# A change to a kernel

A Trainium2 kernel in Tile. Each change is traced through the code before it is run; then its result is given, and at the end why.

## The inputs

The reference program's inputs, by name, type and shape:

~~~text
x: float32 [4, 64, 128, 128]
L0_conv_in_proj_w: float32 [256, 64]
L0_conv_conv_w: float32 [128, 4]
L0_conv_conv_b: float32 [128]
L0_conv_x_proj_w: float32 [36, 128]
L0_conv_dt_proj_w: float32 [128, 4]
L0_conv_dt_proj_b: float32 [128]
L0_conv_A_log: float32 [128, 16]
L0_conv_D: float32 [128]
L0_conv_out_proj_w: float32 [64, 128]
L0_conv_proj_w: float32 [64, 64]
L0_conv_proj_b: float32 [64]
L0_conv_ln_g: float32 [64]
L0_conv_ln_b: float32 [64]
L1_conv_w1: float32 [8, 8, 8]
L1_conv_b1: float32 [8, 8]
L1_conv_w2: float32 [8, 8, 8]
L1_conv_b2: float32 [8, 8]
L2_conv_conv1_w: float32 [64, 64, 3, 3]
L2_conv_conv1_b: float32 [64]
L2_conv_bn1_g: float32 [64]
L2_conv_bn1_b: float32 [64]
L2_conv_bn1_m: float32 [64]
L2_conv_bn1_v: float32 [64]
L2_conv_conv2_w: float32 [64, 64, 3, 3]
L2_conv_conv2_b: float32 [64]
L2_conv_bn2_g: float32 [64]
L2_conv_bn2_b: float32 [64]
L2_conv_bn2_m: float32 [64]
L2_conv_bn2_v: float32 [64]
L2_conv_eca_w: float32 [1, 1, 3]
L3_conv_conv1_w: float32 [64, 64, 3, 3]
L3_conv_conv1_b: float32 [64]
L3_conv_conv2_w: float32 [64, 64, 3, 3]
L3_conv_conv2_b: float32 [64]
L3_conv_ln1_w: float32 [64]
L3_conv_ln1_b: float32 [64]
L3_conv_ln2_w: float32 [64]
L3_conv_ln2_b: float32 [64]
L3_conv_in_proj_w: float32 [256, 64]
L3_conv_conv1d_w: float32 [128, 1, 4]
L3_conv_conv1d_b: float32 [128]
L3_conv_x_proj_w: float32 [132, 128]
L3_conv_dt_proj_w: float32 [128, 4]
L3_conv_dt_proj_b: float32 [128]
L3_conv_A_log: float32 [128, 64]
L3_conv_D_param: float32 [128]
L3_conv_out_proj_w: float32 [64, 128]
L3_conv_fc1_w: float32 [256, 64]
L3_conv_fc1_b: float32 [256]
L3_conv_dw_w: float32 [256, 1, 3, 3]
L3_conv_dw_b: float32 [256]
L3_conv_fc2_w: float32 [64, 256]
L3_conv_fc2_b: float32 [64]
~~~

## The kernel

This version passes the check below. Parts that the changes do not touch are left out, as marked.

~~~python
import math
from contextlib import ExitStack
import numpy as np
import concourse.bass as bass
import concourse.tile as tile
from concourse import mybir
from concourse._compat import with_exitstack
F32 = mybir.dt.float32
AF = mybir.ActivationFunctionType
ALU = mybir.AluOpType
AX = mybir.AxisListType
PSUM = bass.MemoryType.PSUM
DRAM = bass.MemoryType.DRAM
P = 128
B, C, HH, WW = 4, 64, 128, 128
HW = HH * WW
TC = 1024
NH = TC // 512
DI = 128
# ... lines 20 to 25 stand in the diff
RTOL = 10.0 * 128 * 2.0 ** -23
LAMBD = 0.01
def _const_table():
    eye = np.eye(P)
    half = np.kron(np.eye(2), np.ones((C, C)))
    j2 = half / C
    c = np.arange(P)
    shift = [half * (c[:, None] - c[None, :] + 1 == k) for k in range(3)]
    p8, p16, p32 = np.arange(8), np.arange(16), np.arange(32)
    zak = np.kron(np.exp(-2j * np.pi * np.outer(p8, p8) / 8), np.eye(16))
    perm = np.kron(np.eye(8), np.eye(16)[(-p16) % 16])
    ang = 2 * np.pi * np.outer(p16, p16) / 16
    hart = np.kron(np.eye(8), np.cos(ang) + np.sin(ang))
    back = np.einsum(
        "pm,rn->prmn",
        np.exp(-2j * np.pi * np.outer(p8, p8) / 8) / np.sqrt(8.0),
        np.exp(-1j * ang),
    ).reshape(P, P) / (16.0 * np.sqrt(8.0))
    back = np.concatenate([back, back], axis=1)
    k32 = 2 * np.pi * np.outer(p32, p32) / 32
    cos, sin = np.tile(np.cos(k32), (4, 1)), np.tile(np.sin(k32), (4, 1))
    n, y = c[:, None] // SIZE, c[None, :] // SIZE
    dist = (SIZE * ((y - n) % NUM) + c[None, :] % SIZE - P / 2.0) ** 2
    side = np.arange(64, P + 1)[None, :]
    parts = {
        "eye": eye,
        "cent": eye - j2,
        "j2": j2,
        "neye": -eye,
        "sel": np.tile(np.eye(DD), (NQ, 1)),
# ... lines 56 to 72 left out
        "iarea": np.repeat(1.0 / (side * side), P, axis=0),
        "ones": np.ones((P, P)),
    }
    off, at = {}, 0
    for k, v in parts.items():
        off[k] = (at, at + v.shape[1])
# ... lines 79 to 84 stand in the diff
    def __init__(self, nc, pool, cst, upto=None):
        w = _OFF[upto][1] if upto else _CONST.shape[1]
        self.t = pool.tile([P, w], F32, name="cst")
        nc.sync.dma_start(self.t, cst[:, :w])
    def __getattr__(self, k):
        a, b = _OFF[k]
        return self.t[:, a:b]
def _dup(nc, pool, ap, name, eng=None):
    t = pool.tile([P, ap.shape[1]], F32, name=name)
    for h in range(2):
        (eng or nc.sync).dma_start(t[64 * h : 64 * (h + 1)], ap)
    return t
def _rstd(nc, out, in_, eps):
# ... lines 98 to 112 stand in the diff
            cw = cp.tile([P, DI], F32, name=f"cw{k}")
            for h in range(2):
                nc.sync.dma_start(
                    cw[64 * h : 64 * (h + 1)],
                    w["conv_wT"][2 * k + h : 2 * k + h + 1, :].to_broadcast([64, DI]),
                )
            nc.vector.tensor_mul(cw, wx, cw)
            self.taps.append(cw)
        self.wz = cp.tile([P, DI], F32, name="wz")
        nc.vector.memset(self.wz, 0.0)
        nc.sync.dma_start(self.wz[64:], w["in_wT"][:, DI:])
        self.wbc = cp.tile([P, 2 * nst], F32, name="wbc")
        nc.sync.dma_start(self.wbc, w["xp_bcT"])
        self.spread = {}
        for g in sorted({u[1] for u in units if u[0] == "D"}):
            s = self.spread[g] = cp.tile([P, P], F32, name=f"spread{g}")
            nc.vector.tensor_copy(
                s.rearrange("p (q e) -> p q e", q=NQ),
                self.wbc[:, NQ * g : NQ * (g + 1)].unsqueeze(2).to_broadcast([P, NQ, DD]),
            )
        xpd = cp.tile([4, DI], F32, name="xpd")
        nc.sync.dma_start(xpd, w["xp_dt"])
        dtw = cp.tile([4, DI], F32, name="dtw")
        nc.sync.dma_start(dtw, w["dt_wT"])
        pm = self.pm()
        nc.tensor.matmul(pm[:, :DI], xpd, dtw, start=True, stop=True)
        self.wdt = cp.tile([P, DI], F32, name="wdt")
        nc.vector.tensor_copy(self.wdt, pm[:, :DI])
        cols = {}
        for k in ("conv_b", "dt_b", "D"):
            cols[k] = cp.tile([P, 1], F32, name=f"col_{k}")
# ... lines 144 to 237 stand in the diff
            n = NQ * g + q
# ... lines 239 to 271 stand in the diff
            c["no"] = i
            mine = [{"c": c, "kind": u[0], "g": u[1], "js": u[2:] or tuple(range(ND))} for u in self.units]
            for k, u in enumerate(mine):
                later = {j for v in mine[k + 1 :] for j in v["js"]}
                u |= {"hc": {}, "first": k == 0, "stop": set(u["js"]) - later, "end": k + 1 == len(mine)}
                u["at"] = len(its)
                its += [(u, j) for j in u["js"]]
                u["last"] = len(its) - 1
            us += mine
# ... lines 281 to 287 stand in the diff
            if u["kind"] == "D":
                last_mul[u["c"]["no"], j] = u["at"]
        upto = [0.0]
        for u, _ in its:
# ... lines 292 to 300 stand in the diff
                    break
                row = ND * c["no"] + j
                if k == "dl":
                    free = row < 5 or nexp > last_exp[divmod(row - 5, ND)]
                else:
# ... lines 306 to 351 stand in the diff
                if not todo:
                    if nmul == len(groups) or groups[nmul]["c"]["no"] > ready:
                        break
                    if nmul > 1 and groups[nmul - 2]["last"] > i:
                        break
                    v = groups[nmul]
                    v["bxT"], todo, one = self._scaled(v["c"], v["g"])
                    nmul += 1
# ... lines 360 to 374 stand in the diff
                hs, das.pop(i), bxs.pop(i), 0.0 if u["c"].get("reset") else st, ALU.mult, ALU.add
            )
            nc.gpsimd.tensor_copy(st, hs[:, TC - 1 : TC])
# ... lines 378 to 425 stand in the diff
    pw = cp.tile([64, 64], F32, name="pw")
    nc.sync.dma_start(pw, w["proj_w"])
    ow = cp.tile([64, DI], F32, name="ow")
    nc.sync.dma_start(ow, w["out_w"])
    pb = cp.tile([64, 1], F32, name="pb")
    nc.sync.dma_start(pb, w["proj_b"])
    pm = m.pm()
    nc.tensor.matmul(pm[:64, :64], pw, K.cent[:64, :64], start=True, stop=True)
    m1 = cp.tile([64, 64], F32, name="m1")
    nc.vector.tensor_copy(m1, pm[:64, :64])
    pm = m.pm()
    nc.tensor.matmul(pm[:, :64], ow, m1, start=True, stop=True)
    woT = cp.tile([P, 64], F32, name="woT")
    nc.vector.tensor_copy(woT, pm[:, :64])
    cent2 = cp.tile([64, P], F32, name="cent2")
    for h in range(2):
        nc.vector.tensor_copy(cent2[:, 64 * h : 64 * (h + 1)], K.cent[:64, :64])
    pm = m.pm()
    nc.tensor.matmul(pm[:, :1], cent2, pb, start=True, stop=True)
    ob = cp.tile([P, 1], F32, name="ob")
    nc.vector.tensor_copy(ob, pm[:, :1])
# ... lines 447 to 456 stand in the diff
        for h, back in ((0, 3), (1, 2)):
            rows = S[64 * h : 64 * (h + 1)]
            lead = min(back, max(0, back - t0))
            if lead:
                if b:
                    nc.sync.dma_start(rows[:, :lead], x[b - 1, :, HW - lead :])
                else:
                    nc.gpsimd.memset(rows[:, :lead], 0.0)
            nc.sync.dma_start(rows[:, lead:], x[b, :, t0 - back + lead : t0 - back + TC + 2])
# ... lines 466 to 502 stand in the diff
    R = 32
    with tc.tile_pool(name="sob", bufs=2) as sp, tc.tile_pool(name="sobc", bufs=1) as sc, tc.tile_pool(
        name="sobp", bufs=1, space=PSUM
    ) as pp:
        best = sc.tile([P, B, HH // R], F32, name="best")
        for b in range(B):
            img = x1[b].rearrange("c (h r w) -> (c h) r w", h=2, w=C)
            for k in range(HH // R):
                r0 = k * R
                X = sp.tile([P, R + 2, C + 2], F32, name="X", tag="X")
                lo, hi = max(r0 - 1, 0), min(r0 + R + 1, HH)
                at = lo - (r0 - 1)
                nc.gpsimd.memset(X[:, :, 0:1], 0.0)
                nc.gpsimd.memset(X[:, :, C + 1 : C + 2], 0.0)
                if at:
                    nc.gpsimd.memset(X[:, 0:1, :], 0.0)
                if hi < r0 + R + 1:
                    nc.gpsimd.memset(X[:, R + 1 : R + 2, :], 0.0)
                nc.sync.dma_start(X[:, at : at + hi - lo, 1 : C + 1], img[:, lo:hi, :])
                up, mid, dn = X[:, 0:R, :], X[:, 1 : R + 1, :], X[:, 2 : R + 2, :]
                v = sp.tile([P, R, C + 2], F32, name="v", tag="v")
                nc.gpsimd.tensor_add(v, up, dn)
                nc.vector.scalar_tensor_tensor(v, mid, 2.0, v, ALU.mult, ALU.add)
# ... lines 526 to 531 left out
                nc.vector.scalar_tensor_tensor(gy, d[:, :, 1 : C + 1], 2.0, gy, ALU.mult, ALU.add)
# ... lines 533 to 545 left out
def _dual_window(tc, K, lm, nscale, r4):
    nc = tc.nc
    with ExitStack() as ctx:
        cp = ctx.enter_context(tc.tile_pool(name="dw", bufs=1))
        ip = ctx.enter_context(tc.tile_pool(name="dwi", bufs=2))
# ... lines 551 to 557 left out
        nc.scalar.activation(win, K.kcol, AF.Exp, scale=nscale)
# ... lines 559 to 575 left out
        nc.tensor.matmul(pr, K.perm, ph, start=True, stop=True)
# ... lines 577 to 604 left out
        tr = col("tr", 2)
# ... lines 606 to 610 left out
        nc.tensor.matmul(pt, K.ones, tr, start=True, stop=True)
# ... lines 612 to 621 left out
        X = ip.tile([P, 2, P], F32, name="X", tag="X")
# ... lines 623 to 625 left out
        for _ in range(NS_SIGN):
# ... lines 627 to 635 left out
            X = ip.tile([P, 2, P], F32, name="X", tag="X")
# ... lines 637 to 644 left out
        A = cp.tile([P, P], F32, name="A")
        nc.vector.scalar_tensor_tensor(A, pk[:, 0, :], 0.5, qi, ALU.mult, ALU.add)
        X = A
        for _ in range(NS_INV):
# ... lines 649 to 655 left out
            X = ip.tile([P, P], F32, name="Xi", tag="Xi")
# ... lines 657 to 661 left out
        nc.tensor.matmul(pu, X, c, start=True, stop=True)
# ... lines 663 to 676 left out
def layer1(ctx, tc, K, w, x1, x2):
# ... lines 678 to 682 left out
    nc.scalar.activation(lm, mg, AF.Ln, scale=20.0 / (HH * WW))
    nscale = cp.tile([P, 1], F32, name="nscale")
    nc.scalar.activation(nscale, lm, AF.Exp, scale=0.5)
# ... lines 686 to 704 left out
    nc.scalar.activation(hmf, K.dist, AF.Exp, scale=nscale)
# ... lines 706 to 725 left out
    xp = ctx.enter_context(tc.tile_pool(name="l1x", bufs=2))
    wp = ctx.enter_context(tc.tile_pool(name="l1w", bufs=1))
    pa = ctx.enter_context(tc.tile_pool(name="l1p", bufs=4, space=PSUM))
    MU = P // G
    for b in range(B):
        X = xp.tile([P, HH, C], F32, name="X1", tag="X1")
        nc.sync.dma_start(X, x1[b].rearrange("c (h r w) -> (c h) r w", h=2, w=C))
        for g in range(NG):
# ... lines 734 to 745 left out
            for k0 in range(0, G, 8):
                p = ps().rearrange("p (k n) -> p k n", k=8)
                for k in range(8):
                    rows = slice((k0 + k) * MU, (k0 + k + 1) * MU)
# ... lines 750 to 764 left out
            xs = wp.tile([P, G, P], F32, name="xs", tag="xs")
# ... lines 766 to 836 left out
def layer2_convs3(ctx, tc, K, w, w3, x2, x3, t3):
    nc = tc.nc
    cp = ctx.enter_context(tc.tile_pool(name="l2c", bufs=1))
    wp = ctx.enter_context(tc.tile_pool(name="l2w", bufs=3))
# ... lines 841 to 848 left out
    eps = cp.tile([P, 1], F32, name="eps2")
# ... lines 850 to 852 left out
        g, b, m, v, cb = (
            _dup(nc, cp, w[k], f"{k}_") for k in (f"bn{i}_g", f"bn{i}_b", f"bn{i}_m", f"bn{i}_v", f"c{i}_b")
        )
# ... lines 856 to 868 left out
    bufs = []
# ... lines 870 to 876 left out
    a, bb = bufs
    ain, bin_ = (t[:, 1 : HH + 1, 1 : WW + 1] for t in bufs)
    def into(dst, func, scale, bias):
        def done(i, r, h, p):
            at = slice(64 * h, 64 * (h + 1))
            nc.scalar.activation(
# ... lines 883 to 885 left out
                scale=scale if isinstance(scale, float) else scale[at],
                bias=bias[at],
            )
        return done
    NSUM = HH // 2 + 1
    for pr in range(B // 2):
# ... lines 892 to 906 left out
        sq = wp.tile([P, NSUM], F32, name="sq", tag="sq")
        nc.vector.tensor_tensor_scan(sq, K.ones[:, :NSUM], add, 0.0, ALU.mult, ALU.add)
        nc.vector.tensor_mul(sq, sq, K.iarea)
        py = sm.tile([P, NSUM], F32, name="py", tag="py")
        nc.tensor.matmul(py, band, sq, start=True, stop=True)
        sg = wp.tile([P, NSUM], F32, name="sg", tag="sg")
        nc.scalar.activation(sg, py, AF.Sigmoid)
        nc.vector.tensor_mul(sg, sg, sq)
        gate = wp.tile([P, 1], F32, name="gate", tag="gate")
        nc.vector.tensor_reduce(gate, sg, AX.X, ALU.add)
        nc.vector.tensor_scalar_mul(gate, gate, 1.0 / NSUM)
        for r in range(0, HH, 8):
            rows = slice(r, r + 8)
            res = wp.tile([P, 8, WW], F32, name="res2", tag="res2")
            nc.sync.dma_start(res, img2[:, rows, :])
            nc.vector.scalar_tensor_tensor(res, ain[:, rows, :], gate, res, ALU.mult, ALU.add)
            nc.scalar.activation(ain[:, rows, :], res, AF.Relu)
            nc.sync.dma_start(img3[:, rows, :], ain[:, rows, :])
        _conv(tc, cv, wts[2], a, into(bin_, AF.Relu, 1.0, bias3[0]))
        tok = t3[2 * pr : 2 * pr + 2].rearrange("b c (r w) -> (b c) r w", w=WW)
        stage = {}
        def store(i, r, h, p):
            at = slice(64 * h, 64 * (h + 1))
            if r % 16 == 0 and i == 0:
                stage["t"] = wp.tile([P, 16, WW], F32, name="tok", tag="tok", bufs=2)
# ... lines 932 to 935 left out
                nc.sync.dma_start(tok[:, r - 12 : r + 4, :], stage["t"])
        _conv(tc, cv, wts[3], bb, store)
@with_exitstack
def layer3_mamba(ctx, tc, K, w, t3, x3, s3, n3):
    nc = tc.nc
# ... lines 941 to 947 stand in the diff
    woT = cp.tile([P, 64], F32, name="woT")
# ... lines 949 to 957 stand in the diff
        X = c["X"] = m.t("X", 1)
        if t0:
            nc.sync.dma_start(X[:64], t3[b, :, t0 - 1 : t0 - 1 + TC])
        else:
            nc.gpsimd.memset(X[:64, 0:1], 0.0)
            nc.sync.dma_start(X[:64, 1:], t3[b, :, : TC - 1])
        nc.sync.dma_start(X[64:], t3[b, :, t0 : t0 + TC])
    def ahead(c):
        if c is chunks[0]:
            load(c)
        t0 = c["at"][1]
        S = m.t("S", 1, TC + 2)
        if t0:
            nc.gpsimd.tensor_copy(S[:, :2], tail)
# ... lines 972 to 1018 stand in the diff
    R = 16
    HR = (R + 2) // 2
    NK = R // 8
    half = [slice(64 * h, 64 * (h + 1)) for h in range(2)]
    cp = ctx.enter_context(tc.tile_pool(name="ffc", bufs=1))
    wp = ctx.enter_context(tc.tile_pool(name="ffw", bufs=2))
    hp = ctx.enter_context(tc.tile_pool(name="ffp", bufs=1, space=PSUM))
    dp = ctx.enter_context(tc.tile_pool(name="ffd", bufs=2, space=PSUM))
    op = ctx.enter_context(tc.tile_pool(name="ffo", bufs=1, space=PSUM))
# ... lines 1028 to 1043 left out
    for k in range(9):
        for h in range(2):
            nc.vector.tensor_scalar(
                diag[half[h], k, :], K.eye[half[h], half[h]], dww[half[h], 0, k : k + 1], None, ALU.mult
            )
    b2 = _dup(nc, cp, w["fc2_b"], "fc2b_")
    def first(b, r0, H):
# ... lines 1051 to 1063 left out
        for t in range(2):
# ... lines 1065 to 1071 left out
            for q in range(0, HR, 3):
# ... lines 1073 to 1077 left out
                for h in range(2):
                    a, e = max(q, rng[h][0]), min(q + 3, rng[h][1])
                    nc.scalar.activation(
# ... lines 1081 to 1083 left out
                        bias=b1[:, t : t + 1],
# ... lines 1085 to 1087 left out
    H = {}
    for _ in first(*strips[0], H):
        pass
    for n, (b, r0) in enumerate(strips):
# ... lines 1092 to 1094 left out
        H = {}
        ahead = first(*strips[n + 1], H) if n + 1 < len(strips) else iter(())
# ... lines 1097 to 1108 left out
        nc.scalar.activation(g1, g1, AF.Gelu, bias=dwb1)
        g0 = [wp.tile([P, NK, 4, WW], F32, name=f"g0{i}", tag=f"g0{i}") for i in range(2)]
        for kk in range(NK):
            pd = [dp.tile([P, 4, WW], F32, name=f"pd{i}", tag=f"pd{i}") for i in range(2)]
            for k in range(9):
# ... lines 1114 to 1124 left out
                if k % 3 == 2:
                    next(ahead, None)
            for i in range(2):
                nc.scalar.activation(g0[i][:, kk], pd[i], AF.Gelu, bias=dwb[:, i : i + 1])
        for _ in ahead:
            pass
        o = wp.tile([P, NK, 4, WW], F32, name="o3", tag="o3")
# ... lines 1132 to 1145 left out
        for q in range(R // 4):
            nc.sync.dma_start(oimg[:, r0 + 4 * q : r0 + 4 * q + 4, :], o[half[q % 2], q // 2])
def _col(v):
    return v.reshape(-1, 1)
def _mamba_weights(i, pre, conv_w, conv_b, dt_b, d):
# ... lines 1151 to 1157 stand in the diff
        "xp_bcT": xp[r:].T,
        "dt_wT": i[pre + "dt_proj_w"].T,
        "dt_b": _col(dt_b),
        "D": _col(d),
        "A_log": i[pre + "A_log"],
    }
def _weights(i):
    a, c, d = "L0_conv_", "L2_conv_", "L3_conv_"
# ... lines 1166 to 1172 stand in the diff
    }
    w1 = _layer1_weights(*(i["L1_conv_" + k] for k in ("w1", "b1", "w2", "b2")))
    def conv(v):
        return v.transpose(1, 2, 3, 0).reshape(C, 9, C)
    w2 = {"c1": conv(i[c + "conv1_w"]), "c2": conv(i[c + "conv2_w"]), "eca": i[c + "eca_w"].reshape(1, 3)}
    for k in "12":
        w2[f"c{k}_b"] = _col(i[f"{c}conv{k}_b"])
        for s in "gbmv":
            w2[f"bn{k}_{s}"] = _col(i[f"{c}bn{k}_{s}"])
    w3 = _mamba_weights(i, d, i[d + "conv1d_w"], i[d + "conv1d_b"], i[d + "dt_proj_b"], i[d + "D_param"])
# ... lines 1183 to 1189 stand in the diff
    }
    for k in ("ln1_w", "ln1_b", "ln2_w", "ln2_b", "fc1_b", "dw_b", "fc2_b"):
        w3[k] = _col(i[d + k])
    w3["c1_b"], w3["c2_b"] = _col(i[d + "conv1_b"]), _col(i[d + "conv2_b"])
    return {"l0": w0, "l1": w1, "l2": w2, "l3": w3}
@with_exitstack
def kernel_body(ctx, tc, w, cst, x, out):
    nc = tc.nc
    dp = ctx.enter_context(tc.tile_pool(name="dram", bufs=1, space=DRAM))
# ... lines 1199 to 1201 left out
    for upto, layer, *of in (
        ("sel", layer0, w["l0"], x, x1),
        (None, layer1, w["l1"], x1, x2),
        (None, layer2_convs3, w["l2"], w["l3"], x2, x3, t3),
        ("sel", layer3_mamba, w["l3"], t3, x3, s3, n3),
        ("eye", layer3_ffn, w["l3"], n3, s3, out),
    ):
        with tc.tile_pool(name="const", bufs=1) as kp:
            layer(tc, _Consts(nc, kp, cst, upto), *of)
def kernel(**inputs):
    import concourse.bacc as bacc
    from concourse.bass_utils import run_bass_kernel_spmd
    i = {k: np.asarray(v) for k, v in inputs.items()}
    nc = bacc.Bacc("TRN2", target_bir_lowering=False, num_devices=1)
    arrays = {}
    def given(name, a):
        arrays[name] = np.ascontiguousarray(a)
        return nc.dram_tensor(name, a.shape, F32, kind="ExternalInput").ap()
# ... lines 1220 to 1230 left out
~~~

## The check

Each version is built for the chip and then run in the instruction-level simulator with its race detector on. The run must end, and the outputs must be finite and agree with the reference within bounds. A version can fail by a data race, a semaphore race, a deadlock, NaN or inf, wrong values, a read of memory that it has not written, or a refusal by the build. The simulator fills memory that was never written with NaN and refuses most reads of bytes that still belong to an earlier tile. Tile gives a tile its slot at its first write; tiles of one tag take their slots in the order in which the code first writes them, while other ready work may be reordered; a deadlock over slots is found when the kernel is built.

## Change 1, to the kernel above

~~~diff
--- before.py
+++ after.py
@@ -20,6 +20,8 @@
 NUM, SIZE = 4, 32
 NQ, DD = 4, 32
 ND = DI // DD
+NB = TC // P
+_PERM = np.arange(DI).reshape(DD, ND).T.reshape(-1)
 SET6 = "natural_log_exp_and_others"
 G = 16
 NS_SIGN, NS_INV, N_SQUARE = 44, 36, 12
@@ -79,6 +81,7 @@
         at += v.shape[1]
     return np.concatenate(list(parts.values()), axis=1).astype(np.float32), off
 _CONST, _OFF = _const_table()
+_COLS = [slice(512 * h, 512 * (h + 1)) for h in range(NH)]
 def _halves(ap, t0):
     return [ap[:, t0 + 512 * h : t0 + 512 * (h + 1)] for h in range(NH)]
 class _Consts:
@@ -98,15 +101,16 @@
     nc.scalar.activation(out, in_, AF.Ln, bias=eps)
     nc.scalar.activation(out, out, AF.Exp, scale=-0.5)
 class _Mamba:
-    def __init__(self, ctx, tc, K, nst, w, units):
+    def __init__(self, ctx, tc, K, nst, w, units, sz_bufs):
         nc = self.nc = tc.nc
         self.tc = tc
-        self.K, self.nst, self.ng, self.units = K, nst, nst // NQ, units
+        self.K, self.nst, self.ng, self.units, self.sz_bufs = K, nst, nst // NQ, units, sz_bufs
         cp = self.cp = ctx.enter_context(tc.tile_pool(name="mc", bufs=1))
         self.wp = ctx.enter_context(tc.tile_pool(name="mw", bufs=2))
         self.dram = ctx.enter_context(tc.tile_pool(name="md", bufs=2, space=DRAM))
         self.bp = ctx.enter_context(tc.tile_pool(name="mb", bufs=1, space=PSUM))
-        self.misc = ctx.enter_context(tc.tile_pool(name="mm", bufs=2, space=PSUM))
+        self.misc = ctx.enter_context(tc.tile_pool(name="mm", bufs=1, space=PSUM))
+        self.prev, self.seen = {}, None
         wx = _dup(nc, cp, w["in_wT"][:, :DI], "wx")
         self.taps = []
         for k in range(2):
@@ -144,94 +148,109 @@
             nc.sync.dma_start(cols[k], w[k])
         self.conv_b, self.dt_b = cols["conv_b"], cols["dt_b"]
         self.dD = cp.tile([P, P], F32, name="dD")
-        nc.vector.tensor_scalar(self.dD, K.eye, cols["D"], None, ALU.mult)
+        nc.vector.tensor_scalar(
+            self.dD.rearrange("p (j e) -> p j e", j=ND),
+            K.eye.rearrange("p (e j) -> p j e", j=ND),
+            cols["D"],
+            None,
+            ALU.mult,
+        )
         self.A = cp.tile([P, ND, self.ng], F32, name="A")
         with nc.allow_non_contiguous_dma(reason="the states on the partitions"):
             for q in range(NQ):
                 for j in range(ND):
                     nc.sync.dma_start(
                         self.A[DD * q : DD * (q + 1), j, :],
-                        w["A_log"][DD * j : DD * (j + 1), :].rearrange("e (g q) -> e g q", q=NQ)[:, :, q],
+                        w["A_log"].rearrange("(e j) (g q) -> j q e g", j=ND, q=NQ)[j, q],
                     )
         nc.scalar.activation(self.A, self.A, AF.Exp)
         nc.vector.tensor_scalar_mul(self.A, self.A, -1.0)
         self.state = cp.tile([P, ND, self.ng], F32, name="state")
     def pm(self):
-        return self.misc.tile([P, 512], F32, name="pm", tag="pm")
-    def mm(self, pairs):
+        return self.misc.tile([P, TC], F32, name="pm", tag="pm")
+    def piece(self, *steps):
+        yield "piece", len(steps)
         pm = self.pm()
-        for i, (l, r) in enumerate(pairs):
-            self.nc.tensor.matmul(pm, l, r, start=i == 0, stop=i == len(pairs) - 1)
+        for i, step in enumerate(steps):
+            for out, l, r, start, stop in step:
+                self.nc.tensor.matmul(out(pm), l, r, start=start, stop=stop)
+            yield "left", len(steps) - 1 - i
         return pm
+    def halves(self, *pairs):
+        return self.piece(
+            *(
+                [(lambda pm, k=k: pm[: l.shape[1], k], l, r[:, k], i == 0, i == len(pairs) - 1)]
+                for k in _COLS
+                for i, (l, r) in enumerate(pairs)
+            )
+        )
+    def pin(self):
+        ins = self.nc.cur_bb.bb.instructions
+        n = len(ins)
+        while n and ins[n - 1] is not self.seen:
+            n -= 1
+        for i in ins[n:]:
+            if i.engine in self.prev:
+                self.tc.add_manual_dep(
+                    i,
+                    self.prev[i.engine],
+                    mybir.DependencyInfo(mybir.DependencyClass.NoSync, mybir.DependencyReason.DATA),
+                    reason="order",
+                )
+            self.prev[i.engine] = i.name
+        self.seen = ins[-1]
     def t(self, name, bufs=None, w=TC):
         return self.wp.tile([P, w], F32, name=name, tag=name, bufs=bufs)
     def tmp(self, name):
         return self.wp.tile([P, TC], F32, name=name, tag="tmp", bufs=6)
     def prepare(self, c, S, before_silu=None):
         nc, K, nst = self.nc, self.K, self.nst
-        cols = [slice(512 * h, 512 * (h + 1)) for h in range(NH)]
-        xc, sz = c["xc"], c["sz"] = self.t("xc"), self.t("sz")
-        for h in range(NH):
-            a = 512 * h
-            pm = self.mm([(self.taps[0], S[:, a : a + 512]), (self.taps[1], S[:, a + 2 : a + 514])])
-            nc.scalar.activation(xc[:, cols[h]], pm, AF.Identity, bias=self.conv_b)
-        yield
-        for h in range(NH):
-            pm = self.mm([(self.wz, S[:, 512 * h + 2 : 512 * h + 514])])
-            at = nc.scalar.copy(sz[:, cols[h]], pm)
-        tc = self.tc
-        with tc.high_priority():
-            if before_silu:
-                at = before_silu(at)
-            for t in (xc, sz):
-                with tc.issue_after(at.ins):
-                    at = nc.scalar.activation(t, t, AF.Silu)
-            with tc.issue_after(at.ins):
-                nc.scalar.preload_act_table_set(SET6)
-        yield
+        xc, sz = c["xc"], c["sz"] = self.t("xc"), self.t("sz", self.sz_bufs)
+        pm = yield from self.halves((self.taps[0], S[:, :TC]), (self.taps[1], S[:, 2:]))
+        nc.scalar.activation(xc, pm, AF.Identity, bias=self.conv_b)
+        pm = yield from self.halves((self.wz, S[:, 2:]))
+        nc.scalar.copy(sz, pm)
+        if before_silu:
+            before_silu()
+        for t in (xc, sz):
+            nc.scalar.activation(t, t, AF.Silu)
+        nc.scalar.preload_act_table_set(SET6)
+        yield "wait", 2
         pos, e, l, u = (self.tmp(k) for k in ("pos", "e", "l", "u"))
-        for h in range(NH):
-            pm = self.mm([(self.wdt, xc[:, cols[h]])])
-            nc.scalar.activation(e[:, cols[h]], pm, AF.Abs, bias=self.dt_b)
-            nc.scalar.activation(pos[:, cols[h]], pm, AF.Relu, bias=self.dt_b)
-        yield
+        pm = yield from self.halves((self.wdt, xc))
+        nc.scalar.activation(e, pm, AF.Abs, bias=self.dt_b)
+        nc.scalar.activation(pos, pm, AF.Relu, bias=self.dt_b)
         nc.scalar.activation(e, e, AF.Exp, scale=-1.0)
         nc.scalar.activation(l, e, AF.Ln, bias=1.0)
         nc.gpsimd.tensor_scalar(u, e, 1.0, 1.0, ALU.add, ALU.subtract)
+        pm = yield from self.halves((self.wbc[:, nst:], xc))
         cr = self.tmp("cr")
-        for h in range(NH):
-            pm = self.pm()
-            nc.tensor.matmul(pm[:nst], self.wbc[:, nst:], xc[:, cols[h]], start=True, stop=True)
-            nc.scalar.copy(cr[:nst, cols[h]], pm[:nst])
+        nc.scalar.copy(cr[:nst], pm[:nst])
         c["C"] = self.dram.tile([nst, TC], F32, name="c2", tag="c2")
         nc.sync.dma_start(c["C"], cr[:nst])
-        yield
-        for h in range(NH):
-            k = cols[h]
-            pm = self.mm([(K.eye, pos[:, k]), (K.eye, e[:, k]), (K.eye, l[:, k]), (K.neye, u[:, k])])
-            nc.scalar.copy(pos[:, k], pm)
-        d2 = self.dram.tile([2, DI, TC], F32, name="d2", tag="d2")
+        BT = c["BT"] = self.wp.tile([P, NB, nst], F32, name="BT", tag="BT")
+        block = [
+            (lambda pm, k=k: pm[:, nst * k : nst * (k + 1)], xc[:, P * k : P * (k + 1)], self.wbc[:, :nst], True, True)
+            for k in range(NB)
+        ]
+        pm = yield from self.piece(block[: NB // 2], block[NB // 2 :])
+        nc.scalar.copy(BT.rearrange("p k n -> p (k n)"), pm[:, : nst * NB])
+        pm = yield from self.halves((K.eye, pos), (K.eye, e), (K.eye, l), (K.neye, u))
+        nc.scalar.copy(pos, pm)
+        d2 = c["d2"] = self.dram.tile([2, DI, TC], F32, name="d2", tag="d2")
+        c["dl"], c["du"] = {}, {}
         nc.sync.dma_start(d2[0], pos)
         du = self.tmp("dus")
         nc.gpsimd.tensor_mul(du, pos, xc)
         nc.sync.dma_start(d2[1], du)
-        c["d2"], c["dl"], c["du"] = d2, {}, {}
-        yield
-        BT = c["BT"] = self.wp.tile([P, TC // P, nst], F32, name="BT", tag="BT")
+        yield "wait", 2
+        duT = c["duT"] = self.wp.tile([P, NB, DI], F32, name="duT", tag="duT")
+        yield "piece", 1
         pm = self.pm()
-        for k in range(TC // P):
-            nc.tensor.matmul(
-                pm[:, nst * k : nst * (k + 1)], xc[:, P * k : P * (k + 1)], self.wbc[:, :nst], start=True, stop=True
-            )
-        nc.scalar.copy(BT.rearrange("p k n -> p (k n)"), pm[:, : nst * (TC // P)])
-        yield
-        duT = c["duT"] = self.wp.tile([P, TC // P, DI], F32, name="duT", tag="duT")
-        for h in range(NH):
-            pm = self.pm()
-            for k in range(4):
-                nc.tensor.transpose(pm[:, P * k : P * (k + 1)], du[:, P * (4 * h + k) : P * (4 * h + k + 1)], K.eye)
-            nc.scalar.copy(duT[:, 4 * h : 4 * (h + 1), :].rearrange("p k d -> p (k d)"), pm)
-        yield
+        for k in range(NB):
+            nc.tensor.transpose(pm[:, P * k : P * (k + 1)], du[:, P * k : P * (k + 1)], K.eye)
+        yield "left", 0
+        nc.scalar.copy(duT.rearrange("p k d -> p (k d)"), pm)
     def _C(self, c, g):
         t = self.t("cb", 3)
         for q in range(NQ):
@@ -239,33 +258,34 @@
             self.nc.sync.dma_start(t[DD * q : DD * (q + 1)], c["C"][n : n + 1, :].to_broadcast([DD, TC]))
         return t
     def _B(self, c, g):
-        return [self.mm([(self.spread[g], c["xc"][:, 512 * h : 512 * (h + 1)])]) for h in range(NH)]
+        pm = self.pm()
+        for k in _COLS:
+            self.nc.tensor.matmul(pm[:, k], self.spread[g], c["xc"][:, k], start=True, stop=True)
+        return pm
     def _scaled(self, c, g):
         nc = self.nc
-        t = self.wp.tile([P, TC // P, ND, NQ, DD], F32, name="bxT", tag="bxT")
+        t = self.wp.tile([P, NB, NQ, DD, ND], F32, name="bxT", tag="bxT")
         def one(k, q):
-            nc.scalar.activation(
-                t[:, k, :, q, :],
-                c["duT"][:, k, :].rearrange("p (j e) -> p j e", j=ND),
-                AF.Copy,
-                scale=c["BT"][:, k, NQ * g + q : NQ * g + q + 1],
-            )
-        return t, [(k, q) for k in range(TC // P) for q in range(NQ)], one
-    def _sums(self, u):
+            n = NQ * g + q
+            nc.scalar.activation(t[:, k, q].rearrange("p e j -> p (e j)"), c["duT"][:, k, :], AF.Copy, scale=c["BT"][:, k, n : n + 1])
+        return t, [(k, q) for k in range(NB) for q in range(NQ)], one
+    def _sums(self, u, h):
         nc, K, c = self.nc, self.K, u["c"]
-        cols = [slice(512 * h, 512 * (h + 1)) for h in range(NH)]
-        if u["first"]:
+        if u["first"] and h == 0:
             c["y"] = self.bp.tile([P, TC], F32, name="y", tag="y")
-        for k in cols:
-            if u["first"]:
+            for k in _COLS:
                 for j in range(ND):
                     e = slice(DD * j, DD * (j + 1))
                     nc.tensor.matmul(c["y"][e, k], self.dD[:, e], c["xc"][:, k], start=True, stop=False)
-            for j, hc in u["hc"].items():
-                nc.tensor.matmul(
-                    c["y"][DD * j : DD * (j + 1), k], K.sel, hc[:, k], start=False, stop=j in u["stop"]
-                )
-    def run(self, chunks, ahead, behind, early):
+        for j, hc in u["hc"].items():
+            nc.tensor.matmul(
+                c["y"][DD * j : DD * (j + 1), _COLS[h]],
+                K.sel,
+                hc[:, _COLS[h]],
+                start=False,
+                stop=j in u["stop"],
+            )
+    def run(self, chunks, ahead, behind, budget):
         nc = self.nc
         its, us = [], []
         for i, c in enumerate(chunks):
@@ -281,7 +301,6 @@
         n = len(its)
         per = n // len(chunks)
         groups = [u for u in us if u["kind"] == "A"]
-        pairs = [u for u in us if u["kind"] == "D"]
         last_exp, last_mul = {}, {}
         for i, (u, j) in enumerate(its):
             last_exp[u["c"]["no"], j] = i
@@ -292,9 +311,43 @@
             upto.append(upto[-1] + (1.0 if u["kind"] == "A" else 1.55))
         reps = [(k, c, j) for c in chunks for k in ("dl", "du") for j in range(ND)]
         das, bxs = {}, {}
-        nexp = nmul = nC = nB = 0
+        nexp = nmul = nC = 0
         todo, credit = [], 0.0
-        owed, tail = [], iter(())
+        owed, full = [], None
+        feeds = []
+        def step(f, i):
+            f[1:] = next(f[0], ("end", 0)), i
+            if f[1][0] == "end":
+                feeds.remove(f)
+        def started(gen, i):
+            f = [gen, None, i]
+            feeds.append(f)
+            step(f, i)
+            return f
+        def finished(f):
+            while f in feeds:
+                step(f, 0)
+        def holding():
+            return next((f for f in feeds if f[1][0] == "left"), None)
+        def beside(i, left, last):
+            while True:
+                f = holding()
+                if f and (not f[1][1] or (left <= 0 and not last)):
+                    return
+                if not f:
+                    f = next(
+                        (
+                            f
+                            for f in feeds
+                            if not (f[1][0] == "wait" and i < f[2] + f[1][1])
+                            and not (f[1][0] == "piece" and (left <= 0 or (last and f[1][1] > left)))
+                        ),
+                        None,
+                    )
+                    if not f:
+                        return
+                left -= f[1][0] != "wait"
+                step(f, i)
         def replicated(i):
             for k, c, j in list(reps):
                 if "d2" not in c:
@@ -306,46 +359,41 @@
                     free = c["no"] == 0 or last_mul[c["no"] - 1, j] <= i
                 if free:
                     reps.remove((k, c, j))
-                    rows = c["d2"][k == "du", DD * j : DD * (j + 1), :]
+                    rows = c["d2"][k == "du"].rearrange("(e j) t -> j e t", j=ND)[j]
                     t = c[k][j] = self.t(k, 5) if k == "dl" else self.t(f"du{j}", 1)
                     for q in range(NQ):
                         nc.sync.dma_start(t[DD * q : DD * (q + 1)], rows)
-        def transposed(i):
-            v, j = its[i]
-            bx = bxs[i] = self.bp.tile([P, TC], F32, name="bx", tag="bx", bufs=2)
-            for k in range(TC // P):
-                nc.tensor.transpose(
-                    bx[:, P * k : P * (k + 1)], v["bxT"][:, k, j].rearrange("p q e -> p (q e)"), self.K.eye
-                )
+        self.seen = nc.cur_bb.bb.instructions[-1]
         for _ in ahead(chunks[0]):
             pass
         replicated(-1)
-        if pairs[0]["at"] == 0:
-            pairs[0]["bb"] = self._B(chunks[0], pairs[0]["g"])
-            nB = 1
+        its[0][0]["bb"] = self._B(chunks[0], its[0][0]["g"])
+        self.pin()
+        front = None
         for i, (u, j) in enumerate(its):
-            if i % per == 0:
-                k = u["c"]["no"] + 1
-                side = ahead(chunks[k]) if k < len(chunks) else iter(())
-            if i % per == per - early:
-                for _ in side:
-                    pass
+            if i % per == 0 and u["c"]["no"] + 1 < len(chunks):
+                front = started(ahead(chunks[u["c"]["no"] + 1]), i)
+            if i % per == per - 4:
+                finished(front)
                 replicated(i - 1)
-            ready = u["c"]["no"] + (i % per >= per - early)
+            ready = u["c"]["no"] + (i % per >= per - 4)
+            f = holding()
+            if f and not f[1][1]:
+                step(f, i)
             while nC < len(us) and us[nC]["at"] <= i + 6 and us[nC]["c"]["no"] <= ready:
                 if nC > 2 and us[nC - 3]["last"] >= i:
                     break
                 us[nC]["cb"] = self._C(us[nC]["c"], us[nC]["g"])
                 nC += 1
-            while nexp < min(n, i + 3) and its[nexp][1] in its[nexp][0]["c"].get("dl", ()):
+            while nexp < min(n, i + 4) and its[nexp][1] in its[nexp][0]["c"].get("dl", ()):
                 v, k = its[nexp]
-                das[nexp] = self.t("da", 3)
+                das[nexp] = self.t("da", 4)
                 nc.scalar.activation(das[nexp], v["c"]["dl"][k], AF.Exp, scale=self.A[:, k, v["g"] : v["g"] + 1])
                 nexp += 1
             left, slope = len(todo), 0.0
             for v in groups[max(nmul - 1, 0) : nmul + 2]:
                 if v["c"]["no"] <= ready and v["at"] > i:
-                    left += 0 if "bxT" in v else NQ * TC // P
+                    left += 0 if "bxT" in v else NQ * NB
                     slope = max(slope, left / (upto[max(v["at"] - 1, i + 1)] - upto[i]))
             credit += slope * (upto[i + 1] - upto[i])
             while credit >= 0.5:
@@ -360,15 +408,23 @@
                 one(*todo.pop(0))
                 credit -= 1.0
             credit = min(credit, 0.5)
+            if full and full[0] <= i:
+                started(behind(full[1], self.gated(full[1])), i)
+                full = None
             if u["kind"] == "D" and i == u["at"]:
                 for k in range(2):
-                    bxs[i + k] = self.bp.tile([P, TC], F32, name="bx", tag="bx", bufs=2)
-                for h in range(NH):
-                    s = slice(512 * h, 512 * (h + 1))
-                    for k in range(2):
-                        nc.vector.tensor_mul(bxs[i + k][:, s], u["c"]["du"][u["js"][k]][:, s], u["bb"][h])
-            if i + 1 < n and its[i + 1][0]["kind"] == "A":
-                transposed(i + 1)
+                    bx = bxs[i + k] = self.bp.tile([P, TC], F32, name="bx", tag="bx", bufs=2)
+                    nc.vector.tensor_mul(bx, u["c"]["du"][u["js"][k]], u["bb"])
+            v, k = its[i + 1] if i + 1 < n else (None, None)
+            pair = v and v["kind"] == "D" and v["at"] == i + 1
+            if pair:
+                v["bb"] = self._B(v["c"], v["g"])
+            elif v and v["kind"] == "A":
+                bx = bxs[i + 1] = self.bp.tile([P, TC], F32, name="bx", tag="bx", bufs=2)
+                for b in range(NB):
+                    nc.tensor.transpose(
+                        bx[:, P * b : P * (b + 1)], v["bxT"][:, b, :, :, k].rearrange("p q e -> p (q e)"), self.K.eye
+                    )
             hs = self.t("hs", 8)
             st = self.state[:, j, u["g"] : u["g"] + 1]
             nc.vector.tensor_tensor_scan(
@@ -378,48 +434,46 @@
             nc.gpsimd.tensor_mul(hs, hs, u["cb"])
             u["hc"][j] = hs
             if i == u["last"]:
-                owed.append(u)
-            while owed and (owed[0]["last"] + 2 <= i or i + 1 == n):
-                v = owed.pop(0)
-                self._sums(v)
-                if v["end"]:
-                    for _ in tail:
-                        pass
-                    tail = behind(v["c"])
-                    next(tail)
+                owed += [(i + 3, u, h) for h in range(NH)]
+            while owed and not full and (owed[0][0] <= i or i + 1 == n):
+                _, v, h = owed.pop(0)
+                self._sums(v, h)
+                if v["end"] and h == NH - 1:
+                    full = i + 2, v["c"]
+                if i + 1 < n:
+                    break
+            if not pair:
+                v = its[min(i + 2, n - 1)][0]
+                beside(i, budget[u["kind"]], v["kind"] == "D" and v["at"] == i + 2)
             replicated(i)
-            free = nB == 0 or pairs[nB - 1]["at"] <= i
-            if free and nB < len(pairs) and pairs[nB]["at"] - 2 <= i and pairs[nB]["c"]["no"] <= ready:
-                if nB == 0 or pairs[nB - 1]["at"] < i:
-                    pairs[nB]["bb"] = self._B(pairs[nB]["c"], pairs[nB]["g"])
-                    nB += 1
-                    free = False
-            if free and next(side, self) is self:
-                next(tail, None)
-        for _ in tail:
-            pass
+            self.pin()
+        for f in list(feeds):
+            finished(f)
+        finished(started(behind(chunks[-1], self.gated(chunks[-1])), n))
     def gated(self, c):
         yg = self.tmp("yg")
         self.nc.vector.tensor_mul(yg, c["y"], c["sz"])
         return yg
     def project(self, wT, y, plus=None):
-        pm = self.pm()
+        steps = []
         for h in range(NH):
             rows = slice(64 * h, 64 * (h + 1))
+            step = [(lambda pm, r=rows: pm[r, :512], wT, y[:, _COLS[h]], plus is None, True)]
             if plus is not None:
-                self.nc.tensor.matmul(pm[rows], self.K.eye[:, rows], plus, start=True, stop=False)
-            self.nc.tensor.matmul(
-                pm[rows], wT, y[:, 512 * h : 512 * (h + 1)], start=plus is None, stop=True
-            )
-        return pm
+                step.insert(0, (lambda pm, r=rows: pm[r, :512], self.K.eye[:, rows], plus, True, False))
+            steps.append(step)
+        return self.piece(*steps)
     def rstd(self, sq, eps):
-        pv = self.mm([(self.K.j2, sq)])
-        _rstd(self.nc, sq, pv, eps)
+        w = sq.shape[1]
+        pm = yield from self.piece(
+            *([(lambda pm, a=a: pm[:, a : a + 512], self.K.j2, sq[:, a : a + 512], True, True)] for a in range(0, w, 512))
+        )
+        _rstd(self.nc, sq, pm[:, :w], eps)
 @with_exitstack
 def layer0(ctx, tc, K, w, x, x1):
     nc = tc.nc
     units = [("D", 0, 0, 1), ("A", 2), ("D", 0, 2, 3), ("A", 3), ("D", 1, 0, 1), ("D", 1, 2, 3)]
-    m = _Mamba(ctx, tc, K, 16, w, units)
+    m = _Mamba(ctx, tc, K, 16, w, units, 3)
     cp, wp = m.cp, m.wp
     eps = cp.tile([P, 1], F32, name="eps")
     nc.vector.memset(eps, 1e-5)
@@ -447,10 +501,9 @@
     lng = _dup(nc, cp, w["ln_g"], "lng")
     lnb = _dup(nc, cp, w["ln_b"], "lnb")
     finish = []
-    def flush(at=None):
+    def flush():
         while finish:
-            at = finish.pop(0)(at)
-        return at
+            finish.pop(0)()
     def load(c):
         b, t0 = c["at"]
         S = c["S"] = m.t("S", 1, TC + 2)
@@ -466,37 +519,32 @@
     def ahead(c):
         if c is chunks[0]:
             load(c)
-        for n, _ in enumerate(m.prepare(c, c["S"], flush)):
-            if n == 2 and c is not chunks[-1]:
+        for n, said in enumerate(m.prepare(c, c["S"], flush)):
+            yield said
+            if n == 10 and c is not chunks[-1]:
                 load(chunks[c["no"] + 1])
-            yield
-    def behind(c):
-        yg = m.gated(c)
-        yield
+    def behind(c, yg):
         c["res"] = m.t("res", 1, 512)
         for h, src in enumerate(_halves(x[c["at"][0]], c["at"][1])):
             nc.sync.dma_start(c["res"][64 * h : 64 * (h + 1)], src)
-        pm = m.project(woT, yg)
+        yield "wait", 1
+        pm = yield from m.project(woT, yg)
         pc = m.t("pc", 1, 512)
-        nc.scalar.activation(pc, pm, AF.Identity, bias=ob)
+        nc.scalar.activation(pc, pm[:, :512], AF.Identity, bias=ob)
         o = m.t("o", 2, 512)
-        nc.scalar.activation(o, pm, AF.Square, bias=ob)
-        yield
-        m.rstd(o, eps)
-        yield
+        nc.scalar.activation(o, pm[:, :512], AF.Square, bias=ob)
+        yield "wait", 1
+        yield from m.rstd(o, eps)
         nc.gpsimd.tensor_mul(o, pc, o)
-        yield
-        def last(at):
-            with tc.issue_after(at.ins) if at else ExitStack():
-                at = nc.scalar.activation(o, o, AF.Silu, scale=lng, bias=lnb)
+        def last():
+            nc.scalar.activation(o, o, AF.Silu, scale=lng, bias=lnb)
             nc.gpsimd.tensor_add(o, o, c["res"])
             b, t0 = c["at"]
             for h, dst in enumerate(_halves(x1[b], t0)):
                 nc.sync.dma_start(dst, o[64 * h : 64 * (h + 1)])
-            return at
         finish.append(last)
     chunks = [{"at": divmod(i * TC, HW), "reset": i == 0} for i in range(B * HW // TC)]
-    m.run(chunks, ahead, behind, 2)
+    m.run(chunks, ahead, behind, {"A": 2, "D": 4})
     flush()
 def _gradients(ctx, tc, K, x1, out):
     nc = tc.nc
@@ -941,7 +989,7 @@
     units = []
     for k in range(10):
         units += [("D", k // 2, 2 * (k % 2), 2 * (k % 2) + 1), ("A", 5 + k)]
-    m = _Mamba(ctx, tc, K, 64, w, units + [("A", 15)])
+    m = _Mamba(ctx, tc, K, 64, w, units + [("A", 15)], 2)
     cp = m.cp
     eps = cp.tile([P, 1], F32, name="eps3")
     nc.vector.memset(eps, 1e-5)
@@ -949,9 +997,12 @@
     nc.sync.dma_start(woT, w["out_wT"])
     g1, b1, g2, b2 = (_dup(nc, cp, w[k], f"{k}_") for k in ("ln1_w", "ln1_b", "ln2_w", "ln2_b"))
     def centred(x, out):
-        pm = m.mm([(K.cent, x)])
-        nc.scalar.copy(out[0], pm)
-        nc.scalar.activation(out[1], pm, AF.Square)
+        w = x.shape[1]
+        pm = yield from m.piece(
+            *([(lambda pm, a=a: pm[:, a : a + 512], K.cent, x[:, a : a + 512], True, True)] for a in range(0, w, 512))
+        )
+        nc.scalar.copy(out[0], pm[:, :w])
+        nc.scalar.activation(out[1], pm[:, :w], AF.Square)
     tail = cp.tile([P, 2], F32, name="tail")
     def load(c):
         b, t0 = c["at"]
@@ -972,47 +1023,40 @@
         else:
             nc.gpsimd.memset(S[:, :2], 0.0)
         xs, sq = m.tmp("nxc"), m.tmp("nsq")
-        cols = [slice(512 * h, 512 * (h + 1)) for h in range(NH)]
-        for k in cols:
-            centred(c["X"][:, k], (xs[:, k], sq[:, k]))
-        yield
-        for k in cols:
-            m.rstd(sq[:, k], eps)
+        yield from centred(c["X"], (xs, sq))
         if c is not chunks[-1]:
             load(chunks[c["no"] + 1])
-        yield
+        yield "wait", 1
+        yield from m.rstd(sq, eps)
         nc.gpsimd.tensor_mul(xs, xs, sq)
         nc.gpsimd.tensor_scalar(S[:, 2:], xs, g1, b1, ALU.mult, ALU.add)
         if not t0:
             nc.gpsimd.memset(S[:64, 2:3], 0.0)
         nc.gpsimd.tensor_copy(tail, S[:, TC:])
-        yield
+        yield "wait", 4
         yield from m.prepare(c, S)
-    def behind(c):
-        yg = m.gated(c)
+    def behind(c, yg):
         b, t0 = c["at"]
         tr, xr = m.t("tr", 1, 512), m.t("xr", 1, 512)
         for h in range(NH):
             nc.sync.dma_start(tr[64 * h : 64 * (h + 1)], _halves(t3[b], t0)[h])
             nc.sync.dma_start(xr[64 * h : 64 * (h + 1)], _halves(x3[b], t0)[h])
-        yield
-        pm = m.project(woT, yg, tr)
-        nc.scalar.copy(tr, pm)
-        yield
+        yield "wait", 2
+        pm = yield from m.project(woT, yg, tr)
+        nc.scalar.copy(tr, pm[:, :512])
         nc.gpsimd.tensor_add(xr, xr, tr)
+        yield "wait", 1
         xs, o = m.t("ncr", 1, 512), m.t("o", 1, 512)
-        centred(tr, (xs, o))
-        yield
-        m.rstd(o, eps)
-        yield
+        yield from centred(tr, (xs, o))
+        yield "wait", 1
+        yield from m.rstd(o, eps)
         nc.gpsimd.tensor_mul(o, xs, o)
         nc.gpsimd.tensor_scalar(o, o, g2, b2, ALU.mult, ALU.add)
         for h in range(NH):
             nc.sync.dma_start(_halves(s3[b], t0)[h], xr[64 * h : 64 * (h + 1)])
             nc.sync.dma_start(_halves(n3[b], t0)[h], o[64 * h : 64 * (h + 1)])
-        yield
     chunks = [{"at": (b, t0), "reset": t0 == 0} for b in range(B) for t0 in range(0, HW, TC)]
-    m.run(chunks, ahead, behind, 4)
+    m.run(chunks, ahead, behind, {"A": 1, "D": 2})
 @with_exitstack
 def layer3_ffn(ctx, tc, K, w, n3, s3, out):
     nc = tc.nc
@@ -1151,7 +1195,7 @@
     r = i[pre + "dt_proj_w"].shape[1]
     xp = i[pre + "x_proj_w"]
     return {
-        "in_wT": i[pre + "in_proj_w"].T,
+        "in_wT": np.concatenate([i[pre + "in_proj_w"][:DI], i[pre + "in_proj_w"][DI:][_PERM]]).T,
         "conv_wT": conv_w.reshape(DI, 4).T,
         "conv_b": _col(conv_b),
         "xp_dt": xp[:r],
@@ -1166,7 +1210,7 @@
     w0 = _mamba_weights(i, a, i[a + "conv_w"], i[a + "conv_b"], i[a + "dt_proj_b"], i[a + "D"])
     w0 |= {
         "proj_w": i[a + "proj_w"],
-        "out_w": i[a + "out_proj_w"],
+        "out_w": i[a + "out_proj_w"][:, _PERM],
         "proj_b": _col(i[a + "proj_b"]),
         "ln_g": _col(i[a + "ln_g"]),
         "ln_b": _col(i[a + "ln_b"]),
@@ -1183,7 +1227,7 @@
     w3 |= {
         "c1": conv(i[d + "conv1_w"]),
         "c2": conv(i[d + "conv2_w"]),
-        "out_wT": i[d + "out_proj_w"].T,
+        "out_wT": i[d + "out_proj_w"][:, _PERM].T,
         "fc1_wT": i[d + "fc1_w"].T,
         "fc2_wT": i[d + "fc2_w"].T,
         "dw_w": i[d + "dw_w"].reshape(-1, 9),
~~~

### Trace

1. Hunks in order.
- Constants `NB` = 8, `_PERM`, `_COLS`.
- `_Mamba.__init__`: `sz_bufs`; pool `mm` 2 → 1 slot; `prev`, `seen`.
- `dD` with permuted columns, `A` loaded for channel 4e+j; `pm` [P, 1024]; generators `piece`, `halves`; `pin`; `prepare` on whole tiles.
- `_B` returns one `pm`; `bxT` layout [P, NB, NQ, DD, ND]; `_sums` per half.
- `run`: feeds, `holding`, `beside`, `full`; `da` 3 → 4 slots; `dl`/`du` rows permuted; the A transposes inline, strided; `project` and `rstd` become generators.
- `layer0`, `layer3_mamba`: new yields, `sz_bufs` 3 and 2, `load` moved, budgets.
- Weights: z rows and out-projection columns permuted.

2. PSUM. `y` takes 2 banks, `bx` 2 × 2 banks, `pm` 2 banks: 8 of 8. It fits exactly. Every matmul output is at most 512 columns.

3. Is the permutation consistent? `_PERM[32j+e]` = 4e+j.
- `dD[p, 32j+e]` = D[p]·eye[p, 4e+j], so `y` row 32j+e holds channel 4e+j.
- `A`, `dl` and `du` take channel 4e+j on partition 32q+e.
- `t[:, k, q]` as `(e j)` copies `duT` in natural order, and `[:, b, :, :, j]` picks column 4e+j. The group `(q e)` merges: q stride 128 = 32 × 4.
- `sz` rows and `out_w` columns follow `_PERM`.
All agree with the rows of `y`.

4. Accumulation in `pm`. In `halves` each column half lies in its own bank, `start` on the first pair. `project` writes rows 0–63 and 64–127 of bank 0, different quadrants. The `BT` blocks are single start/stop matmuls, 16·8 = 128 or 64·8 = 512 columns, and the copy reads `pm[:, : nst * NB]` only. `cr[:nst]` reads `pm[:nst]`, the rows written as `pm[: l.shape[1], k]`. `rstd` and `centred` read `pm[:, :w]`. No read passes the written part.

5. One `pm` slot plus `pin`, which fixes program order per engine: can a new `pm` be written before the reader of the old one is emitted? Layer 0 has units at 0, 2, 6, 8, 12, 14, so per = 16.
- `_B` for a pair is emitted at i = at−1; its readers `tensor_mul(bx, ..., u["bb"])` come at i = at, ahead of `beside`. At at−1 `if not pair` skips `beside`.
- At at−2, `last` is true: a piece starts only when its length ≤ `left`, and a held piece continues to ("left", 0). At the top of at−1, `if f and not f[1][1]: step(f, i)` emits its reader before `_B`.
- After ("left", 0) each generator emits its PSUM readers and yields "piece" or "wait" before another `self.pm()`.
- `started(behind…)` stops at its first "wait"; `started(ahead…)` stops at "piece". Neither allocates.

6. `finished(front)` at i % per = 12 ignores `holding()`. At 12 the unit is D1(0,1) with at = 12: `_B` was emitted at i = 11 and its readers come later in trip 12, after `finished(front)`. Does `front` still have pieces by then? The piece lengths in `prepare` are 4, 2, wait 2, 2, 2, 2, 8, wait 2, 1: 21 matmul steps.

`beside` charges 1 for each non-wait step. The step from "piece" emits matmul step 0 and yields ("left", n−1). The reader step at the top of a trip is free. `beside` returns whenever a holder stands at ("left", 0), so at most one piece ends per call of `beside`.

Chunk 0, front started at i = 0 ("piece", 4):
- i=0: D, budget 4, `last` (at 2): 4 ≤ 4, four steps, ("left", 0).
- i=1: reader, ("piece", 2); pair (at 2), no `beside`.
- i=2: A, budget 2; its[4] is not a D start; the z piece ends.
- i=3: readers and Silu, ("wait", 2) stamped 3; blocked until 5.
- i=4: `last`, still waiting.
- i=5: pair.
- i=6: D0(2,3), budget 4; wait → ("piece", 2) free, the `wdt` piece ends. its[8] is A.
- i=7: reader; next is A, not a pair; the C piece ends.
- i=8: reader; A, budget 2; the `BT` piece ends.
- i=9: reader, ("piece", 8); two steps, ("left", 6).
- i=10: `last` (at 12): the holder continues with `left <= 0 and not last` false, to ("left", 0).
- i=11: `scalar.copy(pos, pm)`, `d2`, `du`, ("wait", 2); pair, so `_B` takes `pm` as `bb` for unit at 12.
- i=12: `finished(front)` runs: ("piece", 1), `pm = self.pm()`, eight transposes, the `duT` copy.

That count assumes at values 0, 2, 6, 8, 12, 14. Check: D(0,0,1) has `u[2:]` = (0,1), 2 items; A has 4; D 2; A 4; D 2; D 2. Starts 0, 2, 6, 8, 12, 14. The unit at 2 is the A unit, not D. Trips 0 to 2 need correcting.

7. Correction, D starts at 0, 6, 12, 14; pairs at i = 5, 11, 13, 15.
- i=0: four steps, ("left", 0), not `last`.
- i=1: reader; D budget 4; the z piece ends.
- i=2: Silu, ("wait", 2) stamped 2.
- i=3: blocked.
- i=4: `last`, budget 2; wait passes free, piece 2 ≤ 2, `wdt` ends.
- i=5: reader; pair.
- i=6: C piece. i=7: `BT` piece.
- i=8: reader, ("piece", 8), two steps. i=9: two steps.
- i=10: `last`, the remaining four.
- i=11: copy, ("wait", 2) stamped 11; `_B`.
- i=12: `finished(front)` emits the transposes into a new `pm`.
The end state is the same: the `duT` piece is still owed at i = 12, and it is allocated while `bb` waits for readers not yet emitted.

8. Does that close a cycle? The new `pm` needs the release of `bb`, which needs the two VectorE `tensor_mul` of trip 12. With `pin`, TensorE stalls at the transposes. The muls need `bb` (written earlier), `du` of chunk 0 (loaded earlier), and two `bx` slots, freed by scans 10 and 11. Their `bx` transposes were emitted at i = 9 and 10, before the stall. Scans 10 and 11 need `da`, emitted up to i+4 earlier, and `hs` slots. `hs` has 8 slots, freed by `_sums`: unit D0(0,1) (items 0, 1) is summed at i = 4, 5; A2 (items 2–5) at 8, 9; D (6, 7) at 10, 11. `hs` 11 needs item 3 free: done at 9. So the muls need nothing behind the stalled transposes, and the slot frees. No cycle in chunk 0; the tiles are written in code order.

9. Later chunks add the `behind` feed. The end unit has last = 15; sums at next-chunk i = 2, 3 (D1(0,1), last 13, at 0, 1), `full` = 5, `gated` at 5. The first unit (last 1) is owed at 4, held by `not full` until 5, where `gated` is emitted first, so the single `y` slot is read before its rewrite. `hs` at trip 5: item 5 needs item 13 of the former chunk, freed at 1. Item 8 needs item 0, summed at 5 and 6; A2 at 8, 9, item 10 needing item 2: freed at 9.
`front` stands first in `feeds` and wins each trip. Free turns for `behind`: i = 5 is a pair; 6, 7, 8 go to front; 8–10 held; 12 (`last`, budget 4) `project`; 13 reader, wait 1; 14 (`last`) `rstd`; 15 end. At 12 `finished(front)` meets no other holder, since trip 10 ended its piece and trip 11 read it.

10. Does `tmp` (6 slots) hold? Order: e, pos, l, u (written at 5, after the reader step at the top), `yg` at 5, `cr` at 7, `dus` at 11. `cr` is the sixth. Earlier tiles are dead by then, the former `yg` having been read at 12. `dus` at 11 needs a free slot: live are pos, `yg`; e, l, u, `cr` are released. It gets one. The slots come from a free pool, so lifetime alone counts.

11. `sz` 3, `o` 2, `res` 1, `pc` 1 in layer 0. `last` is queued at 15 and flushed at next i = 2, before `res` is rewritten at 5. `load` at n = 10: yields 0–4 (piece 4), 5–7, wait 8, 9, 10; both readers of `S` precede it.

12. Layer 3: per = 10·6+4 = 64, `finished` at 60 inside the last A unit. About 12 front pieces, budget 1 in A trips and completion forced on `last` trips, end well before 60 or without a pending `bb`. A piece longer than `left` does not start on `last`. `sz` 2: the new `sz` is written after the centre, `rstd` and wait 4, past trip 10; `gated` of the former chunk comes at i = 63+3+1+2−64 = 5. `X`: `load` follows `centred`. `tmp`: nxc, nsq, `yg`, then pos, e, l, u after nxc and nsq die; `cr` and `dus` make at most 6 or wait on emitted readers.

13. Ends. At i = n−1 all owed sums drain, `full` is set last, and the final `behind` runs by `finished`. In the last chunk `finished(front)` is a no-op. SBUF grows by 4 KiB (`da`) plus 4 KiB (`sz`, layer 0); the total is not formed here. The strided transpose operand steps 4 elements within a partition, which the Trainium skill page "SBUF — State Buffer" allows for later dims.

14. Weighing. No certain fault was found. The riskiest access is the `duT` `pm` allocated at i = 12 while `bb` is unread; step 8 closes it, as the `tensor_mul(bx, …, u["bb"])` lines depend on nothing behind the stall. Remaining risks are a slot deadlock under `pin` in layer 3, then SBUF space. The forecast is a pass.

Verdict before the run: it passes the check (chance of passing: 62 in 100).

### Result

The version passed the check. It also gave the right result on a Trainium2 chip.

## Why change 1 passed

A near version deadlocked:

~~~text
DeadlockException: Deadlock detected!
Tile sz_773 (needed by I-831, InstTensorCopy from kernel.py::212) is waiting for a slot of tag 'sz' (without tag= or offset=, a tile's tag is its name) of pool 'mw' (bufs=2); all of that tag's slots are held by sz_173, sz_290.
Tile cb_946 (needed by I-947, InstDMACopy from kernel.py::258) is waiting for a slot of tag 'cb' (without tag= or offset=, a tile's tag is its name) of pool 'mw' (bufs=3); all of that tag's slots are held by cb_716, cb_774, cb_835.
If the tiles on a line above must be live at the same time, raise bufs= for their tag or give some of them another tag.
  line 1270, in kernel: with tile.TileContext(nc) as tc:
~~~

From that version to this one:

~~~diff
--- before.py
+++ after.py
@@ -102,8 +102,8 @@
     nc.scalar.activation(out, out, AF.Exp, scale=-0.5)
 class _Mamba:
-    def __init__(self, ctx, tc, K, nst, w, units):
+    def __init__(self, ctx, tc, K, nst, w, units, sz_bufs):
         nc = self.nc = tc.nc
         self.tc = tc
-        self.K, self.nst, self.ng, self.units = K, nst, nst // NQ, units
+        self.K, self.nst, self.ng, self.units, self.sz_bufs = K, nst, nst // NQ, units, sz_bufs
         cp = self.cp = ctx.enter_context(tc.tile_pool(name="mc", bufs=1))
         self.wp = ctx.enter_context(tc.tile_pool(name="mw", bufs=2))
@@ -206,5 +206,5 @@
     def prepare(self, c, S, before_silu=None):
         nc, K, nst = self.nc, self.K, self.nst
-        xc, sz = c["xc"], c["sz"] = self.t("xc"), self.t("sz")
+        xc, sz = c["xc"], c["sz"] = self.t("xc"), self.t("sz", self.sz_bufs)
         pm = yield from self.halves((self.taps[0], S[:, :TC]), (self.taps[1], S[:, 2:]))
         nc.scalar.activation(xc, pm, AF.Identity, bias=self.conv_b)
@@ -364,4 +364,5 @@
                     for q in range(NQ):
                         nc.sync.dma_start(t[DD * q : DD * (q + 1)], rows)
+        self.seen = nc.cur_bb.bb.instructions[-1]
         for _ in ahead(chunks[0]):
             pass
@@ -473,5 +474,5 @@
     nc = tc.nc
     units = [("D", 0, 0, 1), ("A", 2), ("D", 0, 2, 3), ("A", 3), ("D", 1, 0, 1), ("D", 1, 2, 3)]
-    m = _Mamba(ctx, tc, K, 16, w, units)
+    m = _Mamba(ctx, tc, K, 16, w, units, 3)
     cp, wp = m.cp, m.wp
     eps = cp.tile([P, 1], F32, name="eps")
@@ -989,5 +990,5 @@
     for k in range(10):
         units += [("D", k // 2, 2 * (k % 2), 2 * (k % 2) + 1), ("A", 5 + k)]
-    m = _Mamba(ctx, tc, K, 64, w, units + [("A", 15)])
+    m = _Mamba(ctx, tc, K, 64, w, units + [("A", 15)], 2)
     cp = m.cp
     eps = cp.tile([P, 1], F32, name="eps3")
~~~

The weak place is the `sz` tag in layer 0 (16 trips a chunk). `nc.scalar.copy(sz, pm)` for chunk c+1 is emitted at trip 2 of chunk c. Chunk c−1's `sz` is last read by `gated`: the last unit ends at 15, is summed at 15+3 = 18 and 19, and `full = i + 2` gives 21, trip 5. From trip 2 to 5 three `sz` tiles are live. `self.t("sz", self.sz_bufs)` with 3 gives them room.

The other line of the diff, `self.seen = nc.cur_bb.bb.instructions[-1]`, only keeps the first `pin` from chaining the instructions emitted before `ahead(chunks[0])`; it does not change the `sz` slots. The near version had two slots; its message shows `sz_773` waiting behind `sz_173` and `sz_290`. The message does not name the rest of the cycle. Likely: `gated` first writes `yg`, tag `tmp`, which the code writes after `e` and `pos` in trip 5. The check's rule keeps first writes of one tag in code order, and `pin` holds those ScalarE writes behind the stalled copy. The `cb_946` line is likely a consequence, its GpSimd readers standing behind the same stall.

The earlier kernel also had two slots, but emitted `gated` at `last + 2`, trip 1, and had no `pin`. Layer 3 keeps two: `gated` comes at trip 5, the new `sz` at trip 13.

The trace in hindsight. Steps 5, 7 and 8 (the single `pm` slot) and step 3 carried the pass and recount correctly. The risk the near version shows was missed: step 11 lists "`sz` 3" without counting the three live tiles, and step 14 ranks `pm` first.

False: step 6, "`last` (at 2)": the unit at 2 is A; step 7 corrected it. Step 6 also says that only "Trips 0 to 2 need correcting", but step 7's recount moves the work of trips 3 to 10 as well. Step 10, "lifetime alone counts": first writes of a tag also keep code order. Step 12, "About 12 front pieces": nine, two in `ahead` and seven in `prepare`.

Step 12's "end well before 60" was an estimate; step 13 did not form the SBUF total. The result settles both open doubts: no layer 3 deadlock, and the space fits.

To carry over. When a change delays a tile's last reader or fixes program order per engine, count for each tag the tiles live between the trip of the new first write and the trip of the oldest tile's last read, and compare with `bufs`, separately for each layer's trip count.
